# A change to a kernel

A Trainium2 kernel in raw Bass. Each change is traced through the code before it is run; then its result is given, and at the end why.

## The kernel

This version passes the check below. Parts that the changes do not touch are left out, as marked.

~~~python
import concourse.bass as bass
from concourse import mybir
from contextlib import ExitStack
fp32 = mybir.dt.float32
fp32r = mybir.dt.float32r
bf16 = mybir.dt.bfloat16
u32 = mybir.dt.uint32
ALU = mybir.AluOpType
ACT = mybir.ActivationFunctionType
AX = mybir.AxisListType
def flamingo(nc, a, out, scratch, sorted_x, sorted_y):
    P = 128
    B, S, D = a["ctx_T"].shape[0], a["rope_q"].shape[2], a["xT"].shape[0]
    T = B * S
    NC = D // P
    HALF = T // 2
    HB = B // 2
# ... lines 18 to 20 left out
    HPC = 8
# ... lines 22 to 29 left out
    QH = QB // 2
# ... lines 31 to 35 left out
    SEG = [(0, 482), (482, 482), (964, SK - 964)]
# ... lines 37 to 39 left out
    G2 = a["L1_ffn_Wk"].shape[1] // P
    HG = NH2 // G2
    E1 = a["L1_ffn_Wg"].shape[0]
    U0 = B * NC
    SCALE0 = float(HD0) ** -0.5
    SCALE1 = float(P) ** -0.5
    ctx = ExitStack()
    with ctx:
        def sb(name, shape, dt=fp32, stack=ctx):
            return stack.enter_context(nc.sbuf_tensor(name, shape, dt))
        def sem(name):
            return ctx.enter_context(nc.semaphore(name))
# ... lines 52 to 56 left out
        ident = sb("ident", [P, P])
        identb = sb("identb", [P, P], bf16)
        mean_w = sb("mean_w", [P, P])
        causal = sb("causal", [S, S], bf16)
# ... lines 61 to 76 left out
        PS = ctx.enter_context(nc.psum_tensor("PS", [P, 8, 512], fp32))
# ... lines 78 to 88 left out
        att0 = dict(D=sb("d0", [S, 3, HPC, S], stack=st), P=sb("p0", [S, 2, HPC, S], stack=st),
                    T=sb("pt0", [S, 2, HPC, S], stack=st), mx=sb("mx0", [S, 2, HPC], stack=st),
                    sm=sb("sm0", [S, 3, HPC], stack=st))
# ... lines 92 to 144 left out
        qs = sb("qs", [P, B, H1, S], fp32r, stack=st)
# ... lines 146 to 153 left out
        st2 = ExitStack()
        wqhT = sb("wqhT", [P, 2, HI, NC, P], stack=st2)
        kcq = sb("kcq", [P, 2, HI, QB], stack=st2)
        wqrT = sb("wqrT", [DC, 2, HI, 2, QH], stack=st2)
        wkrT = sb("wkrT", [DC, 2, HI, 2, DC], stack=st2)
        wohT = sb("wohT", [P, 2, HI, D], stack=st2)
        kckv = sb("kckv", [P, 2, HI, DC], stack=st2)
        wp = sb("wp", [QH, H1, 2, P], stack=st2)
        ropeq = sb("ropeq", [QH, 4, S], stack=st2)
        qhk = sb("qhk", [P, 2, HALF], stack=st2)
        qlo = sb("qlo", [P, 2, HALF], fp32r, stack=st2)
        rp = sb("rp", [QH, 2, 4, HALF], stack=st2)
        rr = sb("rr", [QH, 2, 2, HALF], stack=st2)
        st2.close()
        st3 = ExitStack()
        kth = sb("kth", [P, 2, SK], fp32r, stack=st3)
        kl2 = sb("kl2", [DC + 2, 2, SK], fp32r, stack=st3)
        qm2 = sb("qm2", [DC + 2, 2, HQ], fp32r, stack=st3)
        prob = sb("prob", [KP, RING, 2, GC], stack=st3)
        ones = sb("ones", [KP, DC], stack=st3)
        keep = sb("keep", [DC + 2, 1], stack=st3)
        mx3 = sb("mx3", [P, MT, 3], stack=st3)
        nmx = sb("nmx", [P, MT], stack=st3)
        nmh = sb("nmh", [MT, P], fp32r, stack=st3)
        nml = sb("nml", [MT, P], fp32r, stack=st3)
# ... lines 179 to 182 left out
        st3.close()
        st.close()
        st = ExitStack()
        h1 = sb("h1", [P, NC, T], stack=st)
        R = sb("R", [P, NC, T], stack=st)
        rope2 = sb("rope2", [P, 2, S], stack=st)
# ... lines 189 to 212 stand in the diff
        m82 = sb("m82", [S, B, 8], stack=st)
        rp2 = sb("rp2", [S, B, E1], stack=st)
        wf2 = sb("wf2", [S, B, E1], stack=st)
        wn2 = sb("wn2", [S, B, E1], stack=st)
        ws2 = sb("ws2", [S, B], stack=st)
        wi2 = sb("wi2", [S, B], stack=st)
        rT2 = sb("rT2", [E1, T], stack=st)
        moe1 = moe_memory("e1", st)
        st.close()
        stage = sem("stage")
        ld_x, ld_in, ld_small = sem("ld_x"), sem("ld_in"), sem("ld_small")
        made = sem("made")
        gate_s = sem("gate_s")
        NORMS = ("n0", "n1", "n2", "n3", "r0", "r1")
        ns = {k: sem(f"norm_{k}") for k in ("mean", "xc", "sq", "var", "sd", "rs")}
        p0 = {k: sem(f"l0_{k}") for k in ("q", "qe", "k", "v", "kx", "o", "vz")}
        ATT = ("s", "mx", "sub", "exp", "sum", "rec", "norm", "t", "pte", "pv", "pve")
        at = {k: sem(f"att_{k}") for k in ATT}
        RTR = ("lg", "lge", "top", "sig", "wt", "t", "te", "st", "x")
        ro0 = {k: sem(f"ro0_{k}") for k in ("lg", "lge", "top", "sig", "x", "oh", "rk", "pos", "eid", "tt", "tok")}
        ro2 = {k: sem(f"ro2_{k}") for k in RTR}
        ms0 = {k: sem(f"m0_{k}") for k in ("wgu", "wdn", "wsh", "sc", "xt", "xe", "gu", "sg", "am", "at", "ae", "y", "ye",
                                           "sgu", "ssg", "sam", "sd", "cb", "res", "zero")}
        ms0["ld"], ms0["st"] = ([sem(f"m0_{k}{i}") for i in range(4)] for k in ("ld", "st"))
        ms0["back"] = [sem(f"m0_back{i}") for i in range(2)]
        ms1 = {k: sem(f"m1_{k}") for k in ("gu", "sg", "act", "aw", "ah", "al", "d", "whi", "wlo", "hh", "hl")}
        ms1["ld"] = [sem(f"m1_ld{i}") for i in range(4)]
        xa = {k: sem(f"xa_{k}") for k in ("rope", "f", "fe", "fd", "qh", "qhe", "qb", "rp", "rr", "qp",
                                          "qlo", "qhi", "qst")}
# ... lines 242 to 249 stand in the diff
        def end_stage(eng, turn):
            eng.drain().then_inc(stage, 1)
            eng.wait_ge(stage, turn * ENG)
        ST_N0, ST_PROJ0, ST_ATT0, ST_OUT0, ST_N1, ST_MOE0, ST_N2 = range(1, 8)
# ... lines 254 to 261 stand in the diff
        UNITS = (0, 0, 0, 0, 2, 4, 6, 8, 11, 14, 16, 18, 21, 24, 27, 30, 31, 33, 36, 39, 39, 39, 39, 39, 39)
        ADDS = (1, 1, 2, None, 3, 4, 5, None, 6, 7, 8, None)
        def key_rows(t):
            return KP if t < KT - 1 else KL
        def slots_before_rows(b):
            return NU + 1 + (0 if b == 0 else NU + 1 + (b - 1) * (NU + 2))
        def slot_sums(i):
            p, late = (i + 1) // 2, i % 2 == 0
            first = NU + 1 + (0 if p == 0 else NU + 2 + (p - 1) * (NU + 4) - (0 if p < B else NU + 1))
            units = UNITS[KT + 5 if late else 7] if p + 1 < B else 0
# ... lines 272 to 278 stand in the diff
            return slice(b * S, (b + 1) * S)
        @block.sync
        def _(sp):
            for c in range(NC):
# ... lines 283 to 288 left out
            sp.dma_start(graw[:, 0:2], a["g_xattn"].rearrange("(o n) -> o n", o=1).to_broadcast([P, 2])).then_inc(ld_small, 16)
            sp.dma_start(graw[:, 2:4], a["g_ffn"].rearrange("(o n) -> o n", o=1).to_broadcast([P, 2])).then_inc(ld_small, 16)
# ... lines 291 to 294 left out
            sp.dma_start(ebias[:], a["L1_ffn_expert_bias"].rearrange("(o n) -> o n", o=1).to_broadcast([S, E1])).then_inc(ld_small, 16)
# ... lines 296 to 298 left out
            sp.dma_start(sorted_x.rearrange("(n p) d -> p n d", p=P), zerof[:, None, :].to_broadcast([P, NT, D])).then_inc(ms0["zero"], 16)
# ... lines 300 to 348 left out
            def load_queries(t):
                hs, j, ld = slice(t * HI, (t + 1) * HI), t % 2, xl["ldq"][t % 2]
# ... lines 351 to 365 left out
            for tab, src in ((kcosT, "rope_kcosT"), (ksinT, "rope_ksinT"), (kcosN, "rope_kcosN"), (ksinN, "rope_ksinN")):
                sp.dma_start(tab[:], a[src]).then_inc(xb["tab"], 16)
# ... lines 368 to 373 left out
            for b in range(-1, B):
# ... lines 375 to 377 left out
                if 0 <= b < B - 1:
                    sp.wait_ge(xb["nrot"], 3 * (b + 1))
                    if b > 0:
                        sp.wait_ge(xb["pv"], 4 * b)
# ... lines 382 to 386 left out
                        body, tail = src.bitcast(fp32)[0:MT - 1, :], src.bitcast(fp32)[MT - 1:MT, MT * P - HQ:P]
                        sp.dma_start(row[:, 0:(MT - 1) * P].rearrange("o (m n) -> o m n", n=P), body).then_inc(xb["qm"], 16)
                        sp.dma_start(row[:, (MT - 1) * P:HQ], tail).then_inc(xb["qm"], 16)
            end_stage(sp, ST_XB)
# ... lines 391 to 412 stand in the diff
            wd1 = a["L1_ffn_Wd"].rearrange("e p (m n) -> e p m n", n=P)
            def load_routing(v, j):
                sp.dma_start(m1["wb"][:, j, :], scratch[bass.ds(v + E0, 1), :].to_broadcast([P, T])).then_inc(ms1["ld"][j], 16)
            def load1(it, first):
# ... lines 417 to 422 left out
            end_stage(sp, ST_R1)
# ... lines 424 to 427 left out
            with sp.Fori(1, E1 // 4) as it:
# ... lines 429 to 434 left out
            for n in range(2 * NC):
                sp.wait_ge(done, n + 1)
                sp.dma_start(out_d[n // 2][:, half(n % 2)], xT[:, n // 2, half(n % 2)]).then_inc(stored, 16)
# ... lines 438 to 440 left out
        def _(pool):
            pool.memset(ident[:], 0.0).then_inc(made, 1)
            pool.memset(mean_w[:], 1.0 / D).then_inc(made, 1)
            pool.memset(causal[:], 0.0).then_inc(made, 1)
# ... lines 445 to 471 left out
            pool.tensor_copy(identb[:], ident[:]).then_inc(made, 1)
            for t in range(ST_N0, ST_ATT0):
                end_stage(pool, t)
            def normalise(m, n0, u):
                pool.wait_ge(at["rec"], n0 + u + 1)
                if u >= 2:
                    pool.wait_ge(at["t"], n0 + u - 1)
                pool.tensor_tensor(m["P"][:, u % 2], m["D"][:, u % 3],
                                   m["sm"][:, u % 3, :, None].to_broadcast([S, HPC, S]), ALU.mult).then_inc(at["norm"], 1)
# ... lines 481 to 520 left out
            for b in range(B):
                pool.indirect_dma_start(back[:, b, :], None, sorted_y, bass.IndirectOffsetOnAxis(ap=pos[:, b:b + 1], axis=0),
                                        bounds_check=NT * P - 1).then_inc(ms0["back"][b // HB], 16)
            for t in range(ST_MOE0, ST_XA):
                end_stage(pool, t)
            def rotate_turned(b, n):
                g, k = n // 3, n % 3
                cols = slice(SEG[g][0], SEG[g][0] + SEG[g][1])
                if k == 0:
                    if g == 0:
                        pool.wait_ge(xb["tab"], 64)
                        pool.wait_ge(xb["ldt"], 32 * (b + 1))
                    pool.tensor_tensor(ksw1[:, cols], ksw1[:, cols], ksinT[:, cols], ALU.mult).then_inc(xb["rot"], 1)
                elif k == 1:
                    pool.tensor_tensor(krt[:, cols], krt[:, cols], kcosT[:, cols], ALU.mult).then_inc(xb["rot"], 1)
                else:
                    pool.wait_ge(xb["rot"], 9 * b + 3 * g + 2)
                    pool.tensor_tensor(krt[:, cols], krt[:, cols], ksw1[:, cols], ALU.add).then_inc(xb["rot"], 1)
            def rotate_values(b, k):
                kv = kvn[:, b % 2]
                if k == 0:
                    pool.wait_ge(xb["tab"], 64)
                    pool.wait_ge(xb["ldn"], 32 * (b + 1))
                    pool.tensor_tensor(kvs, kvs, ksinN[:], ALU.mult).then_inc(xb["nrot"], 1)
                elif k == 1:
                    pool.tensor_tensor(kv, kv, kcosN[:], ALU.mult).then_inc(xb["nrot"], 1)
                else:
                    pool.wait_ge(xb["nrot"], 3 * b + 2)
                    pool.tensor_tensor(kv, kv, kvs, ALU.add).then_inc(xb["nrot"], 1)
            for u in range(2 * H1):
# ... lines 551 to 553 left out
                pool.tensor_tensor(rr[:, u % 2, 0], rp[:, u % 2, 0], rp[:, u % 2, 1], ALU.subtract).then_inc(xa["rr"], 1)
                pool.tensor_tensor(rr[:, u % 2, 1], rp[:, u % 2, 2], rp[:, u % 2, 3], ALU.add).then_inc(xa["rr"], 1)
                if 7 <= u < 25 and u % 2:
                    rotate_turned(0, (u - 7) // 2)
                elif u in (25, 27, 29):
# ... lines 559 to 567 left out
            def add_probabilities(b, s):
# ... lines 569 to 573 left out
                if t == 1:
                    if i >= 2:
                        pool.wait_ge(xb["ad"], 3 * i - 3)
                    pool.tensor_tensor(acc, prob[:, (n - 1) % RING], prob[:, n % RING], ALU.add).then_inc(xb["ap"], 1)
                else:
                    pool.wait_ge(xb["ap"], 8 * i + ADDS[t] - 1)
                    pool.tensor_tensor(acc, acc, prob[:, n % RING], ALU.add).then_inc(xb["ap"], 1)
# ... lines 581 to 588 left out
                            rotate_values(b + 1, k)
                    if b + 2 < B:
                        for _ in range({12: 2, 15: 2, 17: 1, 19: 2, 21: 1, 23: 1}.get(s, 0)):
                            rotate_turned(b + 2, next(turns))
# ... lines 593 to 610 stand in the diff
            end_stage(pool, ST_RT1)
            def low1(it, first, begin=0):
                for j in range(begin, 4):
                    low_weights(moe1, ms1, it * 4 + j, j, first)
            low1(0, True, begin=1)
            with pool.Fori(1, E1 // 4) as it:
# ... lines 617 to 621 left out
        def _(act):
            act.wait_ge(ld_small, 96)
            act.activation(gates[:], graw[:], ACT.Tanh).then_inc(gate_s, 1)
            def norm(t, src):
                s, n = ns, 2 * NORMS.index(t)
                for h in range(2):
# ... lines 628 to 632 left out
                    act.activation(sq[:, :, half(h)], inp[:, :, half(h)], ACT.Square).then_inc(s["sq"], 1)
                for h in range(2):
                    act.wait_ge(s["var"], n + h + 1)
                    act.activation(rstd[:, half(h)], PS[:, 2 + h, 0:HALF], ACT.Sqrt, bias=epsc[:, 0:1]).then_inc(s["sd"], 1)
            norm("n0", None)
            end_stage(act, ST_N0)
            for c in range(NC):
                for h in range(2):
                    act.wait_ge(p0["q"], c * 2 + h + 1)
                    act.activation(q0T[:, c, half(h)], PS[:, c * 2 + h, 0:HALF], ACT.Copy).then_inc(p0["qe"], 1)
            for b in range(0, B, 2):
                act.wait_ge(p0["v"], b // 2 + 1)
                act.activation(v0[:, b:b + 2, :], PS[0:S, b // 2, :].rearrange("p (b n) -> p b n", b=2),
                               ACT.Copy)
            end_stage(act, ST_PROJ0)
            def exps(m, n0, u, scale):
                act.wait_ge(at["sub"], n0 + u + 1)
                act.activation(m["D"][:, u % 3], m["D"][:, u % 3], ACT.Exp, scale=scale).then_inc(at["exp"], 1)
            def keep_transposed(m, n0, u):
                act.wait_ge(at["t"], n0 + u + 1)
                if u >= 2:
                    act.wait_ge(at["pv"], n0 + u - 1)
                act.activation(m["T"][:, u % 2].rearrange("p (k h) s -> p k (h s)", k=2), PS[0:S, 4:6, 0:4 * S],
                               ACT.Copy).then_inc(at["pte"], 1)
            def keep0(u):
                act.wait_ge(at["pv"], u + 1)
                act.activation(o0T[:, u % NC, toks(u // NC)], PS[:, 6 + u % 2, 0:S], ACT.Copy).then_inc(at["pve"], 1)
# ... lines 660 to 673 left out
            for b in range(B):
                act.wait_ge(ro0["tt"], b // 2 + 1)
                act.activation(htok[:, b, :], PS[0:S, 4 + b // 2, (b % 2) * D:(b % 2 + 1) * D], ACT.Copy,
                               scale=sg0[:, b:b + 1]).then_inc(ro0["tok"], 1)
# ... lines 678 to 742 left out
            for s in range(2 * H1 + 3):
# ... lines 744 to 749 left out
                if u >= 0:
                    act.wait_ge(xa["qp"], u + 1)
                    dst = qs[:, (u % 2) * HB:(u % 2) * HB + HB, u // 2, :]
                    act.activation(dst[0:DC], PS[0:DC, 6 + u % 2, 0:HALF].rearrange("p (b s) -> p b s", s=S), ACT.Copy).then_inc(xa["qhi"], 1)
                    if u >= 2:
                        act.wait_ge(xa["qst"], u - 1)
                    act.activation(qlo[DC:P, u % 2], PS[DC:P, 6 + u % 2, 0:HALF], ACT.Copy).then_inc(xa["qlo"], 1)
            end_stage(act, ST_XA)
            def high_keys(b, g):
# ... lines 759 to 762 left out
                act.activation(kth[:, b % 2, cols], krt[:, cols], ACT.Copy).then_inc(xb["kth"], 1)
            def high_queries(b):
# ... lines 765 to 768 left out
                act.activation(qm2[:, b % 2], qs[0:DC + 2, b].rearrange("p h s -> p (h s)"), ACT.Copy,
                               scale=keep[:, 0:1]).then_inc(xb["q2"], 1)
            def probabilities(b, s):
                n, k = b * SP_ + s, key_rows(s % KT)
                act.wait_ge(xb["s"], n + 1)
                if n >= RING:
                    m = n - RING
                    i, t = m // KT, m % KT
                    act.wait_ge(xb["pv"], m // 6 + 1)
# ... lines 778 to 781 left out
                act.activation(prob[0:k, n % RING], PS[0:k, 2 * (n % 2):2 * (n % 2) + 2, 0:GC], ACT.Exp).then_inc(xb["ex"], 1)
            def keep_context(i):
                act.wait_ge(xb["pv"], 2 * i + 2)
                if i >= 1:
                    act.wait_ge(xb["cx"], i)
                act.activation(craw, PS[:, 7, 0:GC], ACT.Copy).then_inc(xb["raw"], 1)
            def keep_sums(i, k):
# ... lines 789 to 791 left out
                act.activation(csum, PS[:, 4 + k % 3, 0:GC], ACT.Copy).then_inc(xb["sums"], 1)
# ... lines 793 to 815 left out
            norm("n3", None)
            end_stage(act, ST_N3)
            norm("r0", hT)
            end_stage(act, ST_R0)
# ... lines 820 to 855 stand in the diff
            act.activation(moe1["hh"][:], h1[:], ACT.Copy).then_inc(ms1["hh"], 1)
            act.wait_ge(ms1["ld"][0], 48)
            act.activation(moe1["wh"][:, 0], moe1["wf"][:, 0], ACT.Copy).then_inc(ms1["whi"], 1)
            act.wait_ge(ro2["lg"], 1)
            act.activation(sc2[:], PS[0:S, 0, 0:B * E1].rearrange("p (b e) -> p b e", e=E1), ACT.Sigmoid).then_inc(ro2["sig"], 1)
            for h in range(2):
                act.wait_ge(ro2["t"], h + 1)
                act.activation(rT2[:, half(h)], PS[0:E1, 2 + h, 0:HALF], ACT.Copy).then_inc(ro2["te"], 1)
            end_stage(act, ST_RT1)
            slices(moe1, ms1, 0, 4, True, 64, 0)
            with act.Fori(1, E1 // 4) as it:
# ... lines 867 to 875 left out
        def _(dve):
            def norm(t, src, dst, w=None):
                s, n = ns, 2 * NORMS.index(t)
                if w is None:
                    for h in range(2):
                        dve.wait_ge(s["mean"], n + h + 1)
                        dve.tensor_tensor(xc[:, :, half(h)], src[:, :, half(h)],
                                          PS[:, h, None, 0:HALF].to_broadcast([P, NC, HALF]), ALU.subtract).then_inc(s["xc"], 1)
                inp = xc if w is None else src
                for h in range(2):
                    dve.wait_ge(s["sd"], n + h + 1)
                    dve.reciprocal(sq[:, 0, half(h)], rstd[:, half(h)]).then_inc(s["rs"], 1)
                    dve.wait_ge(s["rs"], n + h + 1)
                    if w is None:
                        dve.tensor_tensor(dst[:, :, half(h)], inp[:, :, half(h)],
                                          sq[:, 0:1, half(h)].to_broadcast([P, NC, HALF]), ALU.mult)
                    else:
                        for c in range(NC):
                            dve.scalar_tensor_tensor(dst[:, c, half(h)], inp[:, c, half(h)], ln_w[:, w, c:c + 1],
                                                     sq[:, 0, half(h)], ALU.mult, ALU.mult)
            dve.wait_ge(ld_x, 16 * NC)
            norm("n0", xT, hT)
# ... lines 898 to 903 left out
            def shift(m, n0, u):
                banks = PS[0:S, 2 * (u % 2):2 * (u % 2) + 2, 0:4 * S].rearrange("p k (h s) -> p k h s", h=4)
                dve.wait_ge(at["s"], n0 + u + 1)
                dve.tensor_reduce(m["mx"][:, u % 2].rearrange("p (k h) -> p k h", k=2), banks, AX.X, ALU.max).then_inc(at["mx"], 1)
                dve.wait_ge(at["mx"], n0 + u + 1)
                if u >= 3:
                    dve.wait_ge(at["norm"], n0 + u - 2)
                dve.tensor_tensor(m["D"][:, u % 3].rearrange("p (k h) s -> p k h s", k=2), banks,
                                  m["mx"][:, u % 2].rearrange("p (k h) -> p k h", k=2)[:, :, :, None].to_broadcast([S, 2, 4, S]),
                                  ALU.subtract).then_inc(at["sub"], 1)
            def inverse_sum(m, n0, u):
                dve.wait_ge(at["exp"], n0 + u + 1)
                dve.tensor_reduce(m["mx"][:, u % 2], m["D"][:, u % 3], AX.X, ALU.add).then_inc(at["sum"], 1)
                dve.wait_ge(at["sum"], n0 + u + 1)
                dve.reciprocal(m["sm"][:, u % 3], m["mx"][:, u % 2]).then_inc(at["rec"], 1)
# ... lines 919 to 1044 left out
            for u in range(2 * H1 + 2):
                if u < 2 * H1:
# ... lines 1047 to 1050 left out
                    lo = PS[0:QH, bl, 0:HALF].rearrange("p (b s) -> p b s", s=S)
                    hi = PS[0:QH, bl + 1, 0:HALF].rearrange("p (b s) -> p b s", s=S)
# ... lines 1053 to 1088 left out
            def add_probabilities(i, s):
                if s == 8:
                    n = i * KT + 7
                    dve.wait_ge(xb["ex"], n + 1)
                    dve.tensor_tensor(accd, prob[:, (n - 4) % RING], prob[:, n % RING], ALU.add).then_inc(xb["ad"], 1)
                elif s == 0:
# ... lines 1095 to 1097 left out
                    dve.tensor_tensor(accd[0:KL], accd[0:KL], prob[0:KL, n % RING], ALU.add).then_inc(xb["ad"], 1)
                else:
                    dve.wait_ge(xb["ap"], 8 * i + 8)
                    dve.wait_ge(xb["ad"], 3 * i + 2)
                    dve.tensor_tensor(accd, accd, accp[i % 2], ALU.add).then_inc(xb["ad"], 1)
            def inverse_sums(i, j):
                dve.wait_ge(xb["sums"], i + 1)
                dve.reciprocal(crec[:, j * S:(j + 1) * S], csum[:, j * S:(j + 1) * S]).then_inc(xb["inv"], 1)
            def normalise_context(i):
                dve.wait_ge(xb["inv"], 4 * i + 4)
                dve.wait_ge(xb["raw"], i + 1)
                dve.tensor_tensor(cx[:, 4 * (i % 2):4 * (i % 2) + 4], craw.rearrange("p (j s) -> p j s", s=S),
                                  crec.rearrange("p (j s) -> p j s", s=S), ALU.mult).then_inc(xb["cx"], 1)
# ... lines 1111 to 1154 left out
                        add_probabilities(2 * b + s // KT, 8)
            end_stage(dve, ST_XB)
            norm("n3", xT, hT)
            end_stage(dve, ST_N3)
# ... lines 1159 to 1201 stand in the diff
            dve.wait_ge(ms1["hh"], 1)
            dve.tensor_tensor(moe1["hl"][:], h1[:], moe1["hh"][:].bitcast(fp32), ALU.subtract).then_inc(ms1["hl"], 1)
            ro = ro2
            dve.wait_ge(ro["sig"], 1)
            dve.tensor_tensor(lg2[:], sc2[:], ebias[:, None, :].to_broadcast([S, B, E1]), ALU.add).then_inc(ro["lge"], 1)
# ... lines 1207 to 1215 left out
            dve.tensor_tensor(wf2[:], wf2[:], sc2[:], ALU.mult).then_inc(ro["x"], 1)
            dve.wait_ge(ro["x"], B + 2)
            dve.tensor_reduce(ws2[:], wf2[:], AX.X, ALU.add).then_inc(ro["x"], 1)
            dve.wait_ge(ro["x"], B + 3)
            dve.reciprocal(wi2[:], ws2[:]).then_inc(ro["x"], 1)
            dve.wait_ge(ro["x"], B + 4)
            dve.tensor_tensor(wn2[:], wf2[:], wi2[:, :, None].to_broadcast([S, B, E1]), ALU.mult).then_inc(ro["wt"], 1)
# ... lines 1223 to 1225 left out
            with dve.Fori(1, E1 // 4) as it:
# ... lines 1227 to 1230 left out
            for c in range(NC):
                for h in range(2):
                    n = 2 * c + h
                    dve.tensor_tensor(R[:, c, half(h)], R[:, c, half(h)], PS[:, 4 + n, 0:HALF], ALU.add).then_inc(fin, 1)
                    dve.wait_ge(fin, n + 1)
                    dve.scalar_tensor_tensor(xT[:, c, half(h)], R[:, c, half(h)], gates[:, 3:4], xT[:, c, half(h)],
                                             ALU.mult, ALU.add).then_inc(done, 1)
            end_stage(dve, ST_STORE)
        @block.tensor
        def _(pe):
# ... lines 1241 to 1243 left out
            def norm(t, src):
# ... lines 1245 to 1274 left out
            def transpose_unit(m, n0, u):
                pe.wait_ge(at["norm"], n0 + u + 1)
                if u >= 1:
                    pe.wait_ge(at["pte"], n0 + u)
                for h in range(HPC):
                    last = pe.transpose(PS[0:S, 4 + h // 4, (h % 4) * S:(h % 4 + 1) * S], m["P"][:, u % 2, h, :], ident[0:S, 0:S])
                last.then_inc(at["t"], 1)
            def scores0(u):
# ... lines 1283 to 1286 left out
                for k in range(2):
                    bank = PS[0:S, 2 * (u % 2) + k, 0:4 * S]
# ... lines 1289 to 1530 left out
            def queries_keys(b, u):
# ... lines 1532 to 1536 left out
                if u == 0:
                    pe.wait_ge(xb["one"], 1)
                    pe.wait_ge(xb["q2"], b + 1)
                bank = PS[:, next_slot((xb["free"], next(freed))), 0:SEG[g][1]]
                mm(bank, qs[:, b].rearrange("p h s -> p (h s)")[:, cols], kth[:, b % 2, keys], start=True, stop=False)
                mm(bank, qm2[:, b % 2, cols], kl2[:, b % 2, keys], start=False, stop=True).then_inc(xb["fill"], 1)
            def maxima_turned(b):
                k = next_slot((xb["free"], next(freed)))
                pe.wait_ge(xb["nmx"], b + 1)
                pe.transpose(PS[0:MT, k, 0:P], nmx[:], ident[:]).then_inc(xb["fill"], 1)
# ... lines 1547 to 1560 left out
            def values(c):
# ... lines 1562 to 1572 left out
                last.then_inc(xb["pv"], 1)
# ... lines 1574 to 1605 left out
                    if s == 14 and b >= 1:
                        project(b - 1)
            end_stage(pe, ST_XB)
            norm("n3", xT)
# ... lines 1610 to 1616 stand in the diff
                    last = mm(PS[:, n, 0:HALF], wk2[:, c, g * P:(g + 1) * P], h1[:, c, half(q)], start=(c == 0), stop=(c == NC - 1))
                last.then_inc(fs["k"], 1)
            for b in range(B):
                pe.wait_ge(fs["kc"], b + 1)
# ... lines 1621 to 1690 stand in the diff
            route(ro2, h1, wr, E1, wn2)
            end_stage(pe, ST_RT1)
            pe.wait_ge(ms1["hl"], 1)
            open_sums()
            slices(moe1, ms1, 0, 4, True)
            with pe.Fori(1, E1 // 4) as it:
# ... lines 1697 to 1700 left out
def kernel(**inputs):
# ... lines 1702 to 1708 left out
    B, S, D = inputs["x"].shape
# ... lines 1710 to 1713 left out
    H1, P = inputs["L1_xattn_w_kc_q"].shape[0:2]
# ... lines 1715 to 1724 left out
    laid = {
        "ctx_T": turned(ctx), "ctx_Tswap": turned(swap(ctx)), "ctx_N": tiled(ctx), "ctx_Nswap": tiled(swap(ctx)),
        "xT": arg.pop("x").reshape(B * S, D).T,
        "ctx0T": ctx[:, :S].reshape(B * S, DC).T,
        "L0_xattn_WqT": arg.pop("L0_xattn_Wq").T,
        "L0_xattn_WkvT": arg.pop("L0_xattn_Wkv_expand").T,
        "L0_xattn_WoutT": arg.pop("L0_xattn_Wout").T,
        "L0_ffn_router_wT": arg.pop("L0_ffn_router_w").T,
# ... lines 1733 to 1745 left out
    rope_f = np.stack([c2, s2 * sign])
# ... lines 1747 to 1761 left out
~~~

## The check

Each version is built for the chip and then run in the instruction-level simulator with its race detector on. The run must end, and the outputs must be finite and agree with the reference within bounds. A version can fail by a data race, a semaphore race, a deadlock, NaN or inf, wrong values, a read of memory that it has not written, or a refusal by the build. The simulator fills memory that was never written with NaN and refuses most reads of bytes that still belong to an earlier tile.

## Change 1, to the kernel above

~~~diff
--- before.py
+++ after.py
@@ -189,24 +189,21 @@
         st2 = ExitStack()
         kr = sb("kr", [P, G2, T], stack=st2)
         v2 = sb("v2", [S, B, G2 * P], stack=st2)
-        wq2 = sb("wq2", [P, NC, HG * P], stack=st2)
-        wo2 = sb("wo2", [P, HG, D], stack=st2)
-        st3 = ExitStack()
-        wk2 = sb("wk2", [P, NC, G2 * P], stack=st3)
-        wv2 = sb("wv2", [P, NC, G2 * P], stack=st3)
-        ksw = sb("ksw", [P, G2, T], stack=st3)
-        tk = sb("tk", [P, G2, T], stack=st3)
-        st3.close()
-        st3 = ExitStack()
-        q2 = sb("q2", [P, B, HG, S], stack=st3)
-        qsw = sb("qsw", [P, 2, HALF], stack=st3)
-        qt = sb("qt", [P, 2, HALF], stack=st3)
-        vg = sb("vg", [S, B, P], stack=st3)
-        o2 = sb("o2", [P, HG, B, S], stack=st3)
-        att2 = dict(D=sb("d2", [S, 3, HG, S], stack=st3), P=sb("p2", [S, 2, HG, S], stack=st3),
-                    T=sb("pt2", [S, 2, HG, S], stack=st3), mx=sb("mx2", [S, 2, HG], stack=st3),
-                    sm=sb("sm2", [S, 3, HG], stack=st3))
-        st3.close()
+        wq2 = sb("wq2", [P, 2, NC, HG * P], stack=st2)
+        wo2 = sb("wo2", [P, 2, HG, D], stack=st2)
+        wk2 = sb("wk2", [P, NC, G2 * P], stack=st2)
+        wv2 = sb("wv2", [P, NC, G2 * P], stack=st2)
+        ksw = sb("ksw", [P, 4, HALF], stack=st2)
+        tk = sb("tk", [P, 4, HALF], stack=st2)
+        q2 = sb("q2", [P, 2, HG, HALF], stack=st2)
+        qsw = sb("qsw", [P, 2, HALF], stack=st2)
+        qt = sb("qt", [P, 2, HALF], stack=st2)
+        o2 = sb("o2", [P, 2, HG, HB, S], stack=st2)
+        d2 = sb("d2", [S, 3, 4, S], stack=st2)
+        p2 = sb("p2", [S, 2, 4, S], stack=st2)
+        pt2 = sb("pt2", [S, 2, 4 * S], stack=st2)
+        mx2 = sb("mx2", [S, 2, 4], stack=st2)
+        sm2 = sb("sm2", [S, 3, 4], stack=st2)
         st2.close()
         lg2 = sb("lg2", [S, B, E1], stack=st)
         sc2 = sb("sc2", [S, B, E1], stack=st)
@@ -242,8 +239,8 @@
         xl = {k: [sem(f"xa_{k}{i}") for i in range(2)] for k in ("ldf", "ldq")}
         xb = {k: sem(f"xb_{k}") for k in ("tab", "ldt", "ldn", "rot", "nrot", "z", "one", "kth", "kl", "q2", "fill", "free",
                                           "nmx", "nmh", "qm", "s", "ex", "ap", "ad", "pv", "raw", "sums", "inv", "cx")}
-        fs = {k: sem(f"f_{k}") for k in ("ldk", "tab", "k", "kw", "kc", "v", "m",
-                                         "ldq", "ldo", "vg", "q", "qw", "qc", "qs", "qa", "o", "oa")}
+        fs = {k: sem(f"f_{k}") for k in ("ldk", "k", "kw", "kc", "ka", "v", "ve", "m",
+                                         "ldq", "ldo", "q", "qw", "qc", "qs", "qa", "o", "oa")}
         fin, done, stored = sem("fin"), sem("done"), sem("stored")
         block = ctx.enter_context(nc.Block())
         ENG = 5
@@ -254,8 +251,8 @@
         NA = H1 // HI
         ST_XA, ST_XB = ST_N2 + 1, ST_N2 + 2
         ST_N3 = ST_XB + 1
-        ST_R0, ST_KV = ST_N3 + 1, ST_N3 + 2
-        ST_F, ST_R1 = ST_KV + 1, ST_KV + 2
+        ST_R0 = ST_N3 + 1
+        ST_F, ST_R1 = ST_R0 + 1, ST_R0 + 2
         ST_RT1, ST_MOE1, ST_STORE = ST_R1 + 1, ST_R1 + 2, ST_R1 + 3
         SP_ = 2 * KT
         NU = 3 * MT
@@ -272,7 +269,12 @@
             return first + units + (2 if late and p >= 1 else 0)
         def unit_columns(m):
             return slice(m * P, m * P + P) if m < MT - 1 else slice(HQ - P, HQ)
-        QBANK = (0, 2, 4, 5, 6, 7, 1, 3, 4, 5, 6, 7, 6, 7, 6, 7)
+        U2, LEAD = 2 * B * G2, 6
+        def unit2(v):
+            x, k, i = v // HG, v % HG // 4, v % 4
+            return x, k, x % 2 * HB + i
+        def query_bank(n):
+            return 4 + n if n < 4 else 4 + n % 2
         def half(h):
             return slice(h * HALF, (h + 1) * HALF)
         def toks(b):
@@ -391,22 +393,25 @@
             sp.dma_start(wk2[:], a["L1_ffn_Wk"].rearrange("(c p) n -> p c n", p=P)).then_inc(fs["ldk"], 16)
             sp.dma_start(wv2[:], a["L1_ffn_Wv"].rearrange("(c p) n -> p c n", p=P)).then_inc(fs["ldk"], 16)
             for n in range(2):
-                sp.dma_start(rope2[:, n, :], a["rope_f"][n]).then_inc(fs["tab"], 16)
+                sp.dma_start(rope2[:, n, :], a["rope_f"][n]).then_inc(fs["ldk"], 16)
             wq2_d = a["L1_ffn_Wq"].rearrange("(c p) n -> p c n", p=P)
             wo2_d = a["L1_ffn_Wo"].rearrange("(g h p) n -> g p h n", p=P, h=HG)
             def load_wq2(t):
-                sp.dma_start(wq2[:], wq2_d[:, :, bass.ds(t * (HG * P), HG * P)]).then_inc(fs["ldq"], 16)
+                sp.dma_start(wq2[:, t % 2], wq2_d[:, :, t * (HG * P):(t + 1) * (HG * P)]).then_inc(fs["ldq"], 16)
             def load_wo2(t):
-                sp.dma_start(wo2[:], wo2_d[t]).then_inc(fs["ldo"], 16)
-            load_wq2(0)
-            load_wo2(0)
-            for t in range(ST_N3, ST_KV + 1):
+                sp.dma_start(wo2[:, t % 2], wo2_d[t]).then_inc(fs["ldo"], 16)
+            for t in range(2):
+                load_wq2(t)
+                load_wo2(t)
+            for t in range(ST_N3, ST_F):
                 end_stage(sp, t)
-            with sp.Fori(1, G2) as it:
-                sp.wait_ge(fs["q"], it * (2 * HG))
-                load_wq2(it)
-                sp.wait_ge(fs["o"], it * 4)
-                load_wo2(it)
+            for t in range(2, G2):
+                sp.wait_ge(fs["q"], (t - 1) * (2 * HG))
+                sp.wait_ge(fs["ldq"], t * 16)
+                load_wq2(t)
+                sp.wait_ge(fs["o"], (t - 1) * 4)
+                sp.wait_ge(fs["ldo"], t * 16)
+                load_wo2(t)
             end_stage(sp, ST_F)
             wg1 = a["L1_ffn_Wg"].rearrange("e (c p) n -> e p c n", p=P)
             wu1 = a["L1_ffn_Wu"].rearrange("e (c p) n -> e p c n", p=P)
@@ -593,18 +598,23 @@
             end_stage(pool, ST_XB)
             for t in range(ST_N3, ST_F):
                 end_stage(pool, t)
-            with pool.Fori(0, G2) as it:
-                def add_queries(n):
-                    pool.wait_ge(fs["qs"], it * (2 * HG) + n + 1)
-                    q = q2[:, (n // HG) * HB:(n // HG + 1) * HB, n % HG, :]
-                    pool.tensor_tensor(q, q, qt[:, n % 2].rearrange("p (b s) -> p b s", s=S), ALU.add).then_inc(fs["qa"], 1)
-                for n in range(2 * HG - 4):
-                    add_queries(n)
-                for u in range(B):
-                    normalise(att2, it * B + U0, u)
-                    if u < 2:
-                        for n in range(2 * HG - 4 + 2 * u, 2 * HG - 2 + 2 * u):
-                            add_queries(n)
+            def add_queries(n):
+                pool.wait_ge(fs["qs"], n + 1)
+                q = q2[:, n // HG % 2, n % HG]
+                pool.tensor_tensor(q, q, qt[:, n % 2], ALU.add).then_inc(fs["qa"], 1)
+            def normalise2(v):
+                pool.wait_ge(at["rec"], U0 + v + 1)
+                if v >= 2:
+                    pool.wait_ge(at["t"], U0 + v - 1)
+                pool.tensor_tensor(p2[:, v % 2], d2[:, v % 3], sm2[:, v % 3, :, None].to_broadcast([S, 4, S]),
+                                   ALU.mult).then_inc(at["norm"], 1)
+            for n in range(LEAD):
+                add_queries(n)
+            for s in range(U2 + 1):
+                if s >= 1:
+                    normalise2(s - 1)
+                if s + LEAD < U2:
+                    add_queries(s + LEAD)
             end_stage(pool, ST_F)
             end_stage(pool, ST_R1)
             low_weights(moe1, ms1, 0, 0, True)
@@ -820,36 +830,46 @@
             H = P // 2
             for n in range(2 * G2):
                 act.wait_ge(fs["k"], n + 1)
+                if n >= 4:
+                    act.wait_ge(fs["ka"], n - 3)
                 for lo, hi in ((slice(0, H), slice(H, P)), (slice(H, P), slice(0, H))):
-                    act.activation(ksw[lo, n // 2, half(n % 2)], PS[hi, n, 0:HALF], ACT.Copy).then_inc(fs["kw"], 1)
+                    act.activation(ksw[lo, n % 4], PS[hi, n, 0:HALF], ACT.Copy).then_inc(fs["kw"], 1)
             for b in range(B):
                 act.wait_ge(fs["v"], b + 1)
-                act.activation(v2[:, b, :], PS[0:S, b, :], ACT.Copy)
-            end_stage(act, ST_KV)
-            def swap_queries(it, n):
-                act.wait_ge(fs["q"], it * (2 * HG) + n + 1)
+                act.activation(v2[:, b, :], PS[0:S, b, :], ACT.Copy).then_inc(fs["ve"], 1)
+            def swap_queries(n):
+                act.wait_ge(fs["q"], n + 1)
                 if n >= 2:
-                    act.wait_ge(fs["qs"], it * (2 * HG) + n - 1)
-                act.activation(qsw[0:H, n % 2], PS[H:P, QBANK[n], 0:HALF], ACT.Copy).then_inc(fs["qw"], 1)
-                act.activation(qsw[H:P, n % 2], PS[0:H, QBANK[n], 0:HALF], ACT.Copy).then_inc(fs["qw"], 1)
-            with act.Fori(0, G2) as it:
-                n0 = it * B + U0
-                act.activation(vg[:], v2[:, :, bass.ds(it * P, P)], ACT.Copy).then_inc(fs["vg"], 1)
-                for n in range(2 * HG - 4):
-                    swap_queries(it, n)
-                for s in range(B + 3):
-                    if s < B:
-                        exps(att2, n0, s, SCALE1)
-                    if s < 2:
-                        for n in range(2 * HG - 4 + 2 * s, 2 * HG - 2 + 2 * s):
-                            swap_queries(it, n)
-                    if 2 <= s < B + 2:
-                        keep_transposed(att2, n0, s - 2)
-                    if s >= 3:
-                        u = s - 3
-                        act.wait_ge(at["pv"], n0 + u + 1)
-                        act.activation(o2[:, :, u, :].rearrange("p (k h) s -> p k h s", k=2),
-                                       PS[:, 6:8, 0:4 * S].rearrange("p k (h s) -> p k h s", h=4), ACT.Copy).then_inc(at["pve"], 1)
+                    act.wait_ge(fs["qs"], n - 1)
+                bank = query_bank(n)
+                act.activation(qsw[0:H, n % 2], PS[H:P, bank, 0:HALF], ACT.Copy).then_inc(fs["qw"], 1)
+                act.activation(qsw[H:P, n % 2], PS[0:H, bank, 0:HALF], ACT.Copy).then_inc(fs["qw"], 1)
+            def exps2(v):
+                act.wait_ge(at["sub"], U0 + v + 1)
+                act.activation(d2[:, v % 3], d2[:, v % 3], ACT.Exp, scale=SCALE1).then_inc(at["exp"], 1)
+            def keep_turned2(v):
+                act.wait_ge(at["t"], U0 + v + 1)
+                if v >= 2:
+                    act.wait_ge(at["pv"], U0 + v - 1)
+                act.activation(pt2[:, v % 2], PS[0:S, 2, 0:4 * S], ACT.Copy).then_inc(at["pte"], 1)
+            def keep_values2(v):
+                x, k, b = unit2(v)
+                act.wait_ge(at["pv"], U0 + v + 1)
+                if v % HG == 0 and x >= 2:
+                    act.wait_ge(fs["o"], 2 * x - 2)
+                act.activation(o2[:, x % 2, 4 * k:4 * k + 4, b % HB, :], PS[:, 3, 0:4 * S].rearrange("p (h s) -> p h s", s=S),
+                               ACT.Copy).then_inc(at["pve"], 1)
+            for n in range(LEAD):
+                swap_queries(n)
+            for s in range(U2 + 3):
+                if s < U2:
+                    exps2(s)
+                if s + LEAD < U2:
+                    swap_queries(s + LEAD)
+                if s >= 3:
+                    keep_values2(s - 3)
+                if 2 <= s < U2 + 2:
+                    keep_turned2(s - 2)
             end_stage(act, ST_F)
             norm("r1", R)
             end_stage(act, ST_R1)
@@ -1159,43 +1179,54 @@
             norm("r0", hT, h1, 0)
             dve.tensor_copy(R[:], hT[:])
             end_stage(dve, ST_R0)
-            dve.wait_ge(fs["tab"], 32)
+            dve.wait_ge(fs["ldk"], 64)
             cq, sn = (rope2[:, n, None, :].to_broadcast([P, HB, S]) for n in range(2))
             for n in range(2 * G2):
-                k_, w_, t_ = (t[:, n // 2, half(n % 2)].rearrange("p (b s) -> p b s", s=S) for t in (kr, ksw, tk))
+                k_ = kr[:, n // 2, half(n % 2)].rearrange("p (b s) -> p b s", s=S)
+                w_, t_ = (t[:, n % 4].rearrange("p (b s) -> p b s", s=S) for t in (ksw, tk))
                 dve.wait_ge(fs["kw"], 2 * n + 2)
                 dve.tensor_tensor(t_, PS[:, n, 0:HALF].rearrange("p (b s) -> p b s", s=S), cq, ALU.mult).then_inc(fs["kc"], 1)
                 dve.tensor_tensor(w_, w_, sn, ALU.mult).then_inc(fs["m"], 1)
                 dve.wait_ge(fs["kc"], n + 1)
                 dve.wait_ge(fs["m"], n + 1)
-                dve.tensor_tensor(k_, t_, w_, ALU.add)
-            end_stage(dve, ST_KV)
-            def rotate_queries(it, n):
-                dve.wait_ge(fs["qw"], it * (4 * HG) + 2 * n + 2)
-                v = slice((n // HG) * HB, (n // HG + 1) * HB)
-                dve.tensor_tensor(q2[:, v, n % HG, :], PS[:, QBANK[n], 0:HALF].rearrange("p (b s) -> p b s", s=S), cq,
-                                  ALU.mult).then_inc(fs["qc"], 1)
+                dve.tensor_tensor(k_, t_, w_, ALU.add).then_inc(fs["ka"], 1)
+            def rotate_queries(n):
+                dve.wait_ge(fs["qw"], 2 * n + 2)
+                dve.tensor_tensor(q2[:, n // HG % 2, n % HG].rearrange("p (b s) -> p b s", s=S),
+                                  PS[:, query_bank(n), 0:HALF].rearrange("p (b s) -> p b s", s=S), cq, ALU.mult).then_inc(fs["qc"], 1)
                 if n >= 2:
-                    dve.wait_ge(fs["qa"], it * (2 * HG) + n - 1)
+                    dve.wait_ge(fs["qa"], n - 1)
                 dve.tensor_tensor(qt[:, n % 2].rearrange("p (b s) -> p b s", s=S), qsw[:, n % 2].rearrange("p (b s) -> p b s", s=S),
                                   sn, ALU.mult).then_inc(fs["qs"], 1)
-            with dve.Fori(0, G2) as it:
-                for n in range(2 * HG - 4):
-                    rotate_queries(it, n)
-                n0 = it * B + U0
-                for u in range(B + 1):
-                    if u >= 3:
-                        inverse_sum(att2, n0, u - 1)
-                    if u < B:
-                        shift(att2, n0, u)
-                    if u < 2:
-                        inverse_sum(att2, n0, u)
-                        for n in range(2 * HG - 4 + 2 * u, 2 * HG - 2 + 2 * u):
-                            rotate_queries(it, n)
-                for n in range(4):
-                    dve.wait_ge(fs["o"], it * 4 + n + 1)
-                    dve.tensor_tensor(R[:, n % 2, half(n // 2)], R[:, n % 2, half(n // 2)], PS[:, 2 * (n % 2) + n // 2, 0:HALF],
-                                      ALU.add).then_inc(fs["oa"], 1)
+            def shift2(v):
+                bank = PS[0:S, v % 2, 0:4 * S].rearrange("p (h s) -> p h s", s=S)
+                dve.wait_ge(at["s"], U0 + v + 1)
+                dve.tensor_reduce(mx2[:, v % 2], bank, AX.X, ALU.max).then_inc(at["mx"], 1)
+                dve.wait_ge(at["mx"], U0 + v + 1)
+                if v >= 3:
+                    dve.wait_ge(at["norm"], U0 + v - 2)
+                dve.tensor_tensor(d2[:, v % 3], bank, mx2[:, v % 2, :, None].to_broadcast([S, 4, S]),
+                                  ALU.subtract).then_inc(at["sub"], 1)
+            def inverse_sum2(v):
+                dve.wait_ge(at["exp"], U0 + v + 1)
+                dve.tensor_reduce(mx2[:, v % 2], d2[:, v % 3], AX.X, ALU.add).then_inc(at["sum"], 1)
+                dve.wait_ge(at["sum"], U0 + v + 1)
+                dve.reciprocal(sm2[:, v % 3], mx2[:, v % 2]).then_inc(at["rec"], 1)
+            def add_outputs(x, c):
+                dve.wait_ge(fs["o"], 2 * x + c + 1)
+                r = R[:, c, half(x % 2)]
+                dve.tensor_tensor(r, r, PS[:, 6 + c, 0:HALF], ALU.add).then_inc(fs["oa"], 1)
+            for n in range(LEAD):
+                rotate_queries(n)
+            for s in range(U2 + 8):
+                if s < U2:
+                    shift2(s)
+                if 1 <= s < U2 + 1:
+                    inverse_sum2(s - 1)
+                if s + LEAD < U2:
+                    rotate_queries(s + LEAD)
+                if s >= 13 and (s - 13) % HG in (0, 2):
+                    add_outputs((s - 13) // HG, (s - 13) % HG // 2)
             end_stage(dve, ST_F)
             norm("r1", R, h1, 1)
             end_stage(dve, ST_R1)
@@ -1610,7 +1641,7 @@
             end_stage(pe, ST_N3)
             norm("r0", None)
             end_stage(pe, ST_R0)
-            pe.wait_ge(fs["ldk"], 32)
+            pe.wait_ge(fs["ldk"], 64)
             for n in range(2 * G2):
                 g, q = n // 2, n % 2
                 for c in range(NC):
@@ -1621,70 +1652,77 @@
                 for c in range(NC):
                     last = mm(PS[0:S, b, :], h1[:, c, toks(b)], wv2[:, c, :], start=(c == 0), stop=(c == NC - 1))
                 last.then_inc(fs["v"], 1)
-            end_stage(pe, ST_KV)
-            with pe.Fori(0, G2) as it:
-                pe.wait_ge(fs["ldq"], it * 16 + 16)
-                def queries2(n):
-                    if n >= HG:
-                        before = max(m for m in range(n) if QBANK[m] == QBANK[n])
-                        pe.wait_ge(fs["qc"], it * (2 * HG) + before + 1)
-                    elif n == 6:
-                        pe.wait_ge(fs["qc"], it * (2 * HG) + 1)
-                    for c in range(NC):
-                        last_ = mm(PS[:, QBANK[n], 0:HALF], wq2[:, c, (n % HG) * P:(n % HG + 1) * P], h1[:, c, half(n // HG)],
-                                   start=(c == 0), stop=(c == NC - 1))
-                    last_.then_inc(fs["q"], 1)
-                def scores2(u):
-                    if u % HB == 0:
-                        pe.wait_ge(fs["qa"], it * (2 * HG) + (u // HB + 1) * HG)
-                    if u >= 2:
-                        pe.wait_ge(at["sub"], it * B + U0 + u - 1)
-                    kc = kr[:, :, toks(u)][:, bass.ds(it, 1), :].rearrange("p o s -> p (o s)")
-                    for k in range(2):
-                        mm(PS[0:S, 2 * (u % 2) + k, 0:4 * S].rearrange("p (h s) -> p h s", s=S), identb[0:S, 0:S],
-                           causal[:, None, :].to_broadcast([S, 4, S]), start=True, stop=False)
-                        for j in range(4):
-                            last_ = mm(PS[0:S, 2 * (u % 2) + k, j * S:(j + 1) * S], q2[:, u, 4 * k + j, :], kc, start=False, stop=(j == 3))
-                    last_.then_inc(at["s"], 1)
-                def values2(u):
-                    if u == 0:
-                        pe.wait_ge(fs["vg"], it + 1)
-                        pe.wait_ge(fs["qc"], it * (2 * HG) + 2 * HG)
-                    pe.wait_ge(at["pte"], it * B + U0 + u + 1)
-                    if u >= 1:
-                        pe.wait_ge(at["pve"], it * B + U0 + u)
-                    for k in range(2):
-                        last_ = mm(PS[:, 6 + k, 0:4 * S], vg[:, u, :], att2["T"][:, u % 2, 4 * k:4 * k + 4, :].rearrange("p h s -> p (h s)"),
-                                   start=True, stop=True)
-                    last_.then_inc(at["pv"], 1)
-                def outputs2(c, q):
-                    if c == 0:
-                        pe.wait_ge(at["pve"], it * B + U0 + (q + 1) * HB)
-                    if q == 0:
-                        pe.wait_ge(at["sub"], it * B + U0 + B - 1 + c)
-                    for h in range(HG):
-                        last_ = mm(PS[:, 2 * c + q, 0:HALF], wo2[:, h, c * P:(c + 1) * P],
-                                   o2[:, h, q * HB:(q + 1) * HB, :].rearrange("p b s -> p (b s)"), start=(h == 0), stop=(h == HG - 1))
+            def queries2(n):
+                g = n // (2 * HG)
+                if n % (2 * HG) == 0:
+                    pe.wait_ge(fs["ldq"], 16 * max(g + 1, 2))
+                if n < 4:
+                    pe.wait_ge(fs["ve"], query_bank(n) + 1)
+                else:
+                    pe.wait_ge(fs["qc"], max(m for m in range(n) if query_bank(m) == query_bank(n)) + 1)
+                for c in range(NC):
+                    last_ = mm(PS[:, query_bank(n), 0:HALF], wq2[:, g % 2, c, (n % HG) * P:(n % HG + 1) * P], h1[:, c, half(n // HG % 2)],
+                               start=(c == 0), stop=(c == NC - 1))
+                last_.then_inc(fs["q"], 1)
+            def scores2(v):
+                x, k, b = unit2(v)
+                if v == 0:
+                    pe.wait_ge(fs["ve"], B)
+                if v % HG == 0:
+                    pe.wait_ge(fs["ka"], x + 1)
+                if v % 4 == 0:
+                    pe.wait_ge(fs["qa"], v + 4)
+                if v >= 2:
+                    pe.wait_ge(at["sub"], U0 + v - 1)
+                mm(PS[0:S, v % 2, 0:4 * S].rearrange("p (h s) -> p h s", s=S), identb[0:S, 0:S],
+                   causal[:, None, :].to_broadcast([S, 4, S]), start=True, stop=False)
+                for j in range(4):
+                    last_ = mm(PS[0:S, v % 2, j * S:(j + 1) * S], q2[:, x % 2, 4 * k + j, b % HB * S:(b % HB + 1) * S],
+                               kr[:, x // 2, toks(b)], start=False, stop=(j == 3))
+                last_.then_inc(at["s"], 1)
+            def turn2(v):
+                pe.wait_ge(at["norm"], U0 + v + 1)
+                if v >= 1:
+                    pe.wait_ge(at["pte"], U0 + v)
+                for j in range(4):
+                    last_ = pe.transpose(PS[0:S, 2, j * S:(j + 1) * S], p2[:, v % 2, j, :], ident[0:S, 0:S])
+                last_.then_inc(at["t"], 1)
+            def values2(v):
+                x, k, b = unit2(v)
+                pe.wait_ge(at["pte"], U0 + v + 1)
+                if v >= 1:
+                    pe.wait_ge(at["pve"], U0 + v)
+                mm(PS[:, 3, 0:4 * S], v2[:, b, x // 2 * P:(x // 2 + 1) * P], pt2[:, v % 2], start=True, stop=True).then_inc(at["pv"], 1)
+            def outputs2(x, j):
+                k, c, g = j // 4, j % 4 // 2, x // 2
+                if j % 4 == 0:
+                    pe.wait_ge(at["pve"], U0 + HG * x + 4 * (k + 1))
+                if j == 0:
+                    pe.wait_ge(fs["ldo"], 16 * max(g + 1, 2))
+                if j in (0, 2):
+                    if x == 0:
+                        pe.wait_ge(fs["qc"], 3 + c)
+                    else:
+                        pe.wait_ge(fs["oa"], 2 * x - 1 + c)
+                for i in range(2):
+                    h = 4 * k + j % 2 * 2 + i
+                    last_ = mm(PS[:, 6 + c, 0:HALF], wo2[:, g % 2, h, c * P:(c + 1) * P], o2[:, x % 2, h].rearrange("p b s -> p (b s)"),
+                               start=(h == 0), stop=(h == HG - 1))
+                if j in (5, 7):
                     last_.then_inc(fs["o"], 1)
-                for n in range(10):
-                    queries2(n)
-                for s in range(B + 3):
-                    if s < B:
-                        scores2(s)
-                    if s < 3:
-                        for n in range(10 + 2 * s, 12 + 2 * s):
-                            queries2(n)
-                    if s >= 3:
-                        values2(s - 3)
-                    if 2 <= s < B + 2:
-                        transpose_unit(att2, it * B + U0, s - 2)
-                    if s == B:
-                        pe.wait_ge(fs["ldo"], it * 16 + 16)
-                    if B <= s < B + 2:
-                        outputs2(s - B, 0)
-                for c in range(NC):
-                    outputs2(c, 1)
-                pe.wait_ge(fs["oa"], it * 4 + 2)
+            for n in range(LEAD):
+                queries2(n)
+            for s in range(U2 + 7):
+                if s < U2:
+                    scores2(s)
+                if s + LEAD < U2:
+                    queries2(s + LEAD)
+                if s >= 7:
+                    outputs2((s - 7) // HG, (s - 7) % HG)
+                if 3 <= s < U2 + 3:
+                    values2(s - 3)
+                if 2 <= s < U2 + 2:
+                    turn2(s - 2)
             end_stage(pe, ST_F)
             norm("r1", None)
             end_stage(pe, ST_R1)
~~~

### Trace

1. Hunks in order.
- Allocation: `wq2`, `wo2` become double slots; `ksw`, `tk` rings of 4; `q2`, `o2` two slots by half-group; new `d2`, `p2`, `pt2`, `mx2`, `sm2`; `vg` and `att2` go.
- Semaphores: `tab`, `vg` leave; `ka`, `ve` enter. `ST_KV` is removed.
- Index helpers `unit2`, `query_bank`, `LEAD`, `U2` replace `QBANK`.
- SP: rope loads count on `ldk`; `Fori` becomes a Python loop with slot waits.
- Pool, ACT, DVE, PE: one pipeline of `U2` units; PSUM 0/1 scores, 2 transposes, 3 values, 4 to 7 then 4/5 queries, 6/7 outputs.

2. Sizes. `PS[0:S, b, :]` receives `wv2[:, c, :]`, so G2*P = 512 and G2 = 4. The old views `(k h)` with k=2, h=4 give HG = 8. `unit2` needs HB = 4, so B = 8; the printed lines agree (V in banks b, `htok` in banks 4 + b//2). Then U2 = 64, x runs 0..7, g = x//2, half = x%2. S is not printed. A space total cannot be formed because the persistent buffers are left out.

3. Stages. SP and Pool run `range(ST_N3, ST_F)`, which is N3 and R0; ACT, DVE and PE end N3, R0, then F. Every engine passes each turn once, so `turn * ENG` still adds up. The new loads follow `end_stage(sp, ST_XB)`, so the earlier tenants of those bytes are done. `moe1` overlaps st2, but its printed users come after `ST_F`.

4. K phase. `ldk` gets four DMAs, 64; PE and DVE both wait for 64, a full total. ACT at n=4 waits `ka` 1, so add 0 has finished with `ksw[:,0]`; n=7 waits 4, add 3. DVE's `kc` follows `kw` 2n+2, so bank n has one reader at a time. V writes bank b after `kc` b+1, by which both readers are through.

5. Query banks. n=0..3 wait `ve` 5..8 for banks 4..7. n=4 waits `qc` 1, n=5 waits 2, n=6 waits 5 (last user of bank 4 is 4), n=63 waits 62. `qc` n comes after `qw` 2n+2, which covers ACT's two reads. `qsw` is guarded by `qs` n-1, `qt` by `qa` n-1: both are the op two earlier.

6. Could `rotate_queries(n)` overwrite a `q2` slot that PE still reads? At DVE step s it writes n = s+6. For n = 16 (x=2, head 0) s = 10, and `shift2(10)` has just waited `at["s"]` U0+11, so scores 0..10 are finished. Slot 0's readers are units 0..7. In general the last reader is 8x-9 and the wait covers at least 8x-6. For n=63, s=57, covering unit 57 against last reader 47. The DVE wait closes it. Pool's add waits `qs`, which follows the `qc` write; the Trainium skill's page on VectorE says the next op does not start until the pipe empties, and its queue is strict FIFO, so the earlier write is complete when `qs` fires.

7. Scores. `ka` x+1 matches kr group x//2, half x%2, and `toks(b)` with b = x%2*4+i. `qa` v+4 at v = 8x+4k covers heads 4k..4k+3. `sub` U0+v-1 frees bank v%2 from unit v-2. At v=0, `ve` 8 frees banks 0 to 3, so turn2 and values2 inherit them free as well. U0 is the count left by the first attention, as before.

8. Softmax rings. `d2` v%3 waits `norm` U0+v-2, unit v-3. `sm2` v%3 is written after `shift2(v+1)`, which waited for norm of v-2. Does `mx2` collide, with shift and sum sharing it? `inverse_sum2(v)` waits `exp` v, which follows `sub` v, the last reader of the maxima. `shift2(v+2)` overwrites after the reciprocal on the same strict FIFO queue, with other instructions between. `p2` waits `t` U0+v-1, `pt2` waits `pv` U0+v-1: both two units back.

9. Values and outputs. Bank 2 waits `pte` U0+v, bank 3 waits `pve` U0+v. `values2` uses v2[:, b, g*P:], [S,P] by [S,4S] into [P,4S]. `o2` slot x%2 waits `o` 2x-2, all of x-2's sums. `outputs2`: j=0,1 give c=0 heads 0..3, j=2,3 c=1, j=4,5 finish c=0, j=6,7 finish c=1; `start` only at h=0, in different banks 6 and 7, so neither group clears the other's bits. `pve` U0+8x+4(k+1) covers all four batches of half k. Restart of bank 6 waits `oa` 2x-1 (x-1's c=0), bank 7 waits 2x. At x=0, `qc` 3 and 4 free queries 2 and 3. Counts `o` 2x+c+1 match `add_outputs`. Updates of the same R half two x apart are ordered through `oa`, PE, `o`.

10. Ends of loops. PE s max 70: outputs index 63. DVE s max 71: x=7, c=1. ACT s max 66: values 63; transposes 65-2=63. Pool s max 64: normalise 63. Nothing is dropped.

11. Weight slots. t=2 waits `q` 16 and `ldq` 32; t=3 waits `q` 32 and `ldq` 48. PE waits 32, 32, 48, 64. Two loads share `ldq` in flight at first, but nobody waits on 16; later ones go one at a time. `wo2` is the same with `o` 4 and 8 (x 0,1 then 2,3). PE needs `ldq` 48 at step 26 and `ldo` 48 at step 39; SP's `o` 4 comes from step 22, so SP is not stuck behind PE.

12. Deadlock over a middle step s. PE turn2(s-2) needs norm s-2, Pool step s-1, rec from DVE step s-1, exp s-2 from ACT step s-2. values2(s-3) needs `pte` s-3 and `pve` s-4, both ACT step s-1; ACT's keep_values2(s-4) there needs PE's values2(s-4), which stands before turn2(s-3) in PE step s-1. ACT's order, values before transposed, therefore agrees with PE's. DVE rotate(s+6) needs queries of the same PE step, placed after scores2(s) and before outputs2. PE queries need `qc` from DVE step s-2. add_outputs at DVE step 8x+13 needs PE step 8x+12; PE's restart at 8x+15 needs DVE 8x+13. Every edge points backwards or earlier in the same step.

13. Legality. Pool touches only SBUF. DVE has at most one PSUM input. All matmul outputs stay inside one bank. No printed line still uses a removed name.

14. Weighing: no fault was found. The riskiest access is the unguarded-looking `q2` overwrite, closed by `dve.wait_ge(at["s"], U0 + v + 1)` in `shift2`. What remains is space, with unseen sizes. The forecast is a pass.

Verdict before the run: it passes the check (chance of passing: 87 in 100).

### Result

The version failed with a data race.

~~~text
RaceCondition: Single-core race (core 0)
WRITE(mx2) without proper synchronization with prior op READ(mx2) which is DVE instruction #901, but this WRITE is only synchronized with DVE instructions through #900.
Prior Instruction I-6045 : DVE Reciprocal wait:S[att_sum]>=17 out=[dt.float32@sm2_set:[[12, 100], [1, 4]]] in=[dt.float32@mx2_set:[[8, 100], [1, 4]]]  update:S[att_rec]++1
Current Instruction I-6051 : DVE TensorReduce wait:S[att_s]>=19 out=[dt.float32@mx2_set:[[8, 100], [1, 4]]] in=[dt.float32@PS_set:[[4096, 100], [100, 4], [1, 100]]] op=AluOpType.max axis=AxisListType.X  update:S[att_mx]++1
~~~

## Trying a fix

With U0 = 16, `att_sum` >= 17 marks the reciprocal of `inverse_sum2(0)`, DVE instruction #901. `att_s` >= 19 marks the maximum of `shift2(2)`. Both use `mx2[:, 0]`. DVE has waited for the sum, which covers #900, but for nothing that follows #901; rotating query 7 in between adds no such wait. Program order does not supply completion, so step 8's argument from the FIFO queue fails. The old loop reached `inverse_sum(att2, n0, u - 1)` before the shift, whose wait on that sum also covered the earlier reciprocal. The changed loop runs `shift2(s)` before `inverse_sum2(s - 1)`. From unit 2 on, the maximum therefore needs `att_rec` of unit v-2, count U0 + v - 1. Waiting in `shift2` keeps the new order. The rings `sm2`, `d2`, `qt` and `tk` already have waits that cover their reuse.

~~~diff
--- before.py
+++ after.py
@@ -1202,4 +1202,6 @@
                 bank = PS[0:S, v % 2, 0:4 * S].rearrange("p (h s) -> p h s", s=S)
                 dve.wait_ge(at["s"], U0 + v + 1)
+                if v >= 2:
+                    dve.wait_ge(at["rec"], U0 + v - 1)
                 dve.tensor_reduce(mx2[:, v % 2], bank, AX.X, ALU.max).then_inc(at["mx"], 1)
                 dve.wait_ge(at["mx"], U0 + v + 1)
~~~

At v = 2 the wait asks for 17, which the reciprocal of unit 0 supplies; at v = 63 it asks for 78, unit 61. That reciprocal was issued one DVE step earlier and the next one comes after the wait, so neither a deadlock nor a semaphore race arises. No space is added. Every other ring reuse rechecked has a wait that covers it. The remaining risk is a fault hidden behind this first message. Chance of passing: 89 in 100.

The patched version passed the check.

The pass confirms the race on `mx2`, and the check finds no second fault behind it; the patched version was not run on a chip. The patch cures the fault in one place, and no part of the change is taken back. It gives up a little freedom: each maximum from `shift2(2)` on is held until the reciprocal of two units earlier has finished.

## Why change 1 failed

The rule is the race check's: a VectorE write needs a wait or an explicit drain, issued before it, that covers the prior reader, on the same engine too. Before the change, the wait for one unit's sum stood between the previous unit's reciprocal and the next maximum in the same slot of `mx`.

No run on a chip tested for harm, which is likely absent, since VectorE is strict FIFO; there the added wait would then mainly state for the check an order that the queue already gives. What the Trainium skill's VectorE page measured as stale is a read after a write; this is a write after a read.

The trace in hindsight. Step 8 named the right collision and closed it falsely: "`shift2(v+2)` overwrites after the reciprocal on the same strict FIFO queue, with other instructions between." Issue order was taken for completion, without asking which wait proves the reciprocal finished.

The code answers that. In the printed lines of the failing version `at["rec"]` is awaited only by Pool. Its result returns to DVE as `at["norm"]`, and `shift2` awaits `U0 + v - 2`, unit v-3, after the reduce has already been issued. Unit v-2 is the one needed.

The kernel's own habit was a warning: `dve.wait_ge(at["mx"], U0 + v + 1)` orders one DVE instruction behind another. Comparing the new order (`shift2(s)`, then `inverse_sum2(s-1)`) with the old would have shown that the wait on a sum no longer stands between a reciprocal and the overwrite.

Step 6 also leaned on the pipe emptying; the skill page warns that this does not make a same-engine read-after-write safe. The order of `qc` before `qs` was not what the message reported, and the patched version keeps it, so the conclusion of step 6 stands under this check.

To carry over. When a software pipeline reorders two uses of one scratch buffer on VectorE, find for each overwrite a wait or an explicit drain issued before it that covers the last reader. Queue order on VectorE does not satisfy this race check.
